# A change to a kernel

A Trainium2 kernel in raw Bass. Each change is traced through the code before it is run; then its result is given, and at the end why.

## The inputs

From the reference program:

~~~python
kernel_name = 'mk_seq_postln_d1_jaxref_r8_97cdf3'
_drawn_inputs = setup_inputs
def setup_inputs(seed: int=0):
    np.random.seed(seed)
    _w = jnp.asarray
    def _L0_attn_setup():
        import jax, jax.numpy as jnp
        import numpy as np
        D = 128
        B, L = (4, 1024)
        EPS = 1e-06
        key = jax.random.key(seed)
        ks = jax.random.split(key, 5)
        scale = 0.02
        X = jax.random.normal(ks[0], (B, L, D), dtype=jnp.float32)
        Wq = jax.random.normal(ks[1], (D, D), dtype=jnp.float32) * scale
        Wk = jax.random.normal(ks[2], (D, D), dtype=jnp.float32) * scale
        Wv = jax.random.normal(ks[3], (D, D), dtype=jnp.float32) * scale
        Wc = jax.random.normal(ks[4], (D, D), dtype=jnp.float32) * scale
        return {'X': X, 'Wq': Wq, 'Wk': Wk, 'Wv': Wv, 'Wc': Wc}
    _L0_attn_in = _L0_attn_setup()
    def _L0_ffn_setup():
        import jax, jax.numpy as jnp
        import numpy as np
        B, S, D, F, E, TOP_K = (4, 256, 128, 512, 8, 2)
        LN_EPS = 1e-05
        key = jax.random.key(seed)
        ks = jax.random.split(key, 4)
        sc = lambda fan_in: 1.0 / np.sqrt(fan_in)
        return {'x': jax.random.normal(ks[0], (B, S, D), jnp.float32), 'W1': jax.random.normal(ks[1], (E, D, F), jnp.float32) * sc(D), 'b1': jnp.zeros((E, F), jnp.float32), 'W2': jax.random.normal(ks[2], (E, F, D), jnp.float32) * sc(F), 'b2': jnp.zeros((E, D), jnp.float32), 'Wr': jax.random.normal(ks[3], (D, E), jnp.float32) * sc(D), 'br': jnp.zeros((E,), jnp.float32), 'gamma': jnp.ones((D,), jnp.float32), 'beta': jnp.zeros((D,), jnp.float32)}
    _L0_ffn_in = _L0_ffn_setup()
    _d = {'L0_attn_X': _L0_attn_in['X'], 'L0_attn_Wq': _L0_attn_in['Wq'], 'L0_attn_Wk': _L0_attn_in['Wk'], 'L0_attn_Wv': _L0_attn_in['Wv'], 'L0_attn_Wc': _L0_attn_in['Wc'], 'L0_ffn_W1': _L0_ffn_in['W1'], 'L0_ffn_b1': _L0_ffn_in['b1'], 'L0_ffn_W2': _L0_ffn_in['W2'], 'L0_ffn_b2': _L0_ffn_in['b2'], 'L0_ffn_Wr': _L0_ffn_in['Wr'], 'L0_ffn_br': _L0_ffn_in['br'], 'L0_ffn_gamma': _L0_ffn_in['gamma'], 'L0_ffn_beta': _L0_ffn_in['beta']}
    _x0 = _d['L0_attn_X']
    _d['L0_attn_X'] = jax.random.normal(jax.random.fold_in(jax.random.key(seed), 1), (8, 256, 128), dtype=_x0.dtype)
    del _x0
    return _d
def setup_inputs(seed=0):
    import zlib
    import numpy as np
    out = dict(_drawn_inputs(seed))
    spreads = {'L0_ffn_b1': (0.0, 0.341),
     'L0_ffn_b2': (0.0, 0.278),
     'L0_ffn_br': (0.0, 0.1),
     'L0_ffn_gamma': (1.0, 0.2),
     'L0_ffn_beta': (0.0, 0.1)}
    factors = {'L0_attn_Wq': 8.0, 'L0_attn_Wk': 8.0, 'L0_attn_Wv': 8.0, 'L0_attn_Wc': 8.0}
    for name, (base, spread) in spreads.items():
        noise = np.random.default_rng([zlib.crc32(name.encode()), seed]).standard_normal(out[name].shape)
        drawn = base * np.exp(spread * noise) if base else spread * noise
        out[name] = jnp.asarray(drawn.astype(out[name].dtype))
    for name, factor in factors.items():
        out[name] = (out[name] * factor).astype(out[name].dtype)
    return out
~~~

## The kernel

This version passes the check below. Parts that the changes do not touch are left out, as marked.

~~~python
import concourse.bass as bass
from concourse import mybir
from contextlib import ExitStack
F32 = mybir.dt.float32
U32 = mybir.dt.uint32
ALU = mybir.AluOpType
ACT = mybir.ActivationFunctionType
AX = mybir.AxisListType
ATTN_EPS = 1e-6
LN_EPS = 1e-5
TOP_K = 2
def attention_free_moe_block(nc, xt_d, x_d, wkvqc_d, w1b_d, w2_d, b2_d, wr_d, rows_d, ident_d, out_d):
    B, S, D = x_d.shape
    E = w1b_d.shape[0]
    NF = w2_d.shape[2] // D
    F = NF * D
    NT = S // 128
    GB = 512 // S
    G, GS = B // GB, GB * S
    P = G + GB - 1
    WARM = 3
# ... lines 22 to 27 stand in the diff
        def psum(name, shape, dt=F32):
            return ctx.enter_context(nc.psum_tensor(name, shape, dt))
        def sem(name):
            return ctx.enter_context(nc.semaphore(name))
        xt = sb("xt", [D, B * S])
# ... lines 33 to 37 left out
        ident = sb("ident", [128, 128])
        ones = sb("ones", [128, S])
# ... lines 40 to 46 stand in the diff
        k_exp = sb("k_exp", [D, B * S])
        v_sb = sb("v_sb", [D, B * S])
        q_tanh = sb("q_tanh", [D, B * S])
        k_sum = [sb(f"k_sum{p}", [D, S]) for p in range(R)]
        k_inv = [sb(f"k_inv{p}", [D, S]) for p in range(R)]
        kv = [sb(f"kv{p}", [D, S]) for p in range(R)]
        kv_sum = [sb(f"kv_sum{p}", [D, S]) for p in range(R)]
        kv_gate = [sb(f"kv_gate{p}", [D, S]) for p in range(R)]
        o_t = [sb(f"o_t{p}", [D, S]) for p in range(R)]
        res1 = [sb(f"res1_{p}", [128, NT, D]) for p in range(R)]
# ... lines 57 to 81 left out
        y = [sb(f"y_{p}", [128, NT, D]) for p in range(2)]
        z = sb("z", [128, NT, D])
# ... lines 84 to 95 stand in the diff
        kvq_ps = [bank[0:3], bank[5:8]]
        first_kvq_ps = [[bank[3][:, 0:S], bank[4][:, 0:S], bank[2][:, 0:S]],
                        [bank[0][:, 0:S], bank[1][:, 0:S], bank[2][:, S:2 * S]]]
        warm_ps = bank[2][:, 0:S]
        attn_ps = bank[3][:, 0:S]
        x1t_ps = bank[4][:, 0:S]
# ... lines 102 to 108 stand in the diff
        in_x = [sem(f"in_x{n}") for n in range(2)]
        in_small = sem("in_small")
        const_ok = sem("const_ok")
# ... lines 112 to 117 left out
        q_tanh_ok = sem("q_tanh_ok")
# ... lines 119 to 122 left out
        kv_gate_ok = sem("kv_gate_ok")
        o_t_ok = sem("o_t_ok")
# ... lines 125 to 135 stand in the diff
        x1t_in_ps = sem("x1t_in_ps")
        x1_t_ok = sem("x1_t_ok")
# ... lines 138 to 150 left out
        w1_in = [sem(f"w1_in{s}") for s in range(R * TOP_K)]
        w2_in = [sem(f"w2_in{s}") for s in range(R * TOP_K)]
        b2_in = [sem(f"b2_in{s}") for s in range(R * TOP_K)]
        h_in_ps = sem("h_in_ps")
        h_ok = sem("h_ok")
        out_in_ps = sem("out_in_ps")
# ... lines 157 to 159 left out
        x1_b2_ok = sem("x1_b2_ok")
        x1_beta_ok = sem("x1_beta_ok")
        y0_ok = sem("y0_ok")
        y_ok = sem("y_ok")
        y_last_ok = sem("y_last_ok")
        z_ok = sem("z_ok")
        zg_ok = sem("zg_ok")
        u_ok = sem("u_ok")
        center_ok = sem("center_ok")
        fin_last_ok = sem("fin_last_ok")
        fin_ok = sem("fin_ok")
        out_dma = [sem(f"out_dma{p}") for p in range(2)]
# ... lines 172 to 177 stand in the diff
                sp.dma_start(xt[:, b * S:(b + 1) * S], xt_d[:, b * S:(b + 1) * S]).then_inc(in_xt[b], 16)
            for g in range(1, G):
                sp.dma_start(xt[:, g * GS:(g + 1) * GS], xt_d[:, g * GS:(g + 1) * GS]
                             ).then_inc(in_xt[pieces(GB * g) - 1], 16)
                if g == 1:
                    sp.dma_start(x_tok[:, 0:GB * NT, :], x_d[0:GB].rearrange("b (j t) d -> t (b j) d", t=128)).then_inc(in_x[0], 16)
# ... lines 184 to 186 left out
            sp.dma_start(x_tok[:, GB * NT:, :], x_d[GB:].rearrange("b (j t) d -> t (b j) d", t=128)).then_inc(in_x[1], 16)
            def fetch(b):
                sp.wait_ge(top_i_ok, b + 1)
                if b >= R:
                    sp.wait_ge(out_in_ps, TOP_K * (b - R + 1))
                    sp.wait_ge(x1_b2_ok, b - R + 1)
# ... lines 193 to 204 left out
            def store(b):
                if b < B - 1:
                    sp.wait_ge(fin_ok, b + 1)
                else:
                    sp.wait_ge(fin_last_ok, 1)
                sp.dma_start(out_d[b, :, :].rearrange("(j t) d -> t j d", t=128),
# ... lines 211 to 219 stand in the diff
        @block.tensor
        def _(pe):
            def project_first(b, n, ready):
                pe.wait_ge(in_xt[b], 16)
                pe.matmul(first_kvq_ps[b][n], wkvqc[:, n * D:(n + 1) * D], xt[:, b * S:(b + 1) * S], start=True,
                          stop=True).then_inc(ready, 1)
            def project(g, n, ready, read):
                if g >= 2:
                    pe.wait_ge(read, pieces(GB * (g - 2) + 1))
                pe.wait_ge(in_xt[pieces(GB * g) - 1], 16)
                pe.matmul(kvq_ps[g % 2][n][:, :], wkvqc[:, n * D:(n + 1) * D], xt[:, g * GS:(g + 1) * GS],
                          start=True, stop=True).then_inc(ready, 1)
# ... lines 232 to 240 left out
            def attn_out(b):
# ... lines 242 to 244 left out
                else:
                    pe.wait_ge(res1_ok, b)
                for t in range(NT):
                    mm = pe.matmul(attn_ps[:, t * D:(t + 1) * D], o_t[b % R][:, t * 128:(t + 1) * 128], wc_half[:, :],
                                   start=True, stop=True)
                mm.then_inc(attn_in_ps, 1)
            def transpose_x1(b):
# ... lines 252 to 256 left out
                for t in range(NT):
                    mm = pe.transpose(x1t_ps[:, t * 128:(t + 1) * 128], x1[b % R][:, t, :], ident[:, :])
                mm.then_inc(x1t_in_ps, 1)
            def router(b):
                pe.wait_ge(x1_t_ok, b + 1)
                pe.matmul(logit_ps, x1_sum[b % R][:, 0:1].to_broadcast([D, 128]), wr[:, :], start=True,
                          stop=True).then_inc(logit_in_ps, 1)
            def up(b, k, chunks=range(NF)):
                s = TOP_K * (b % R) + k
                if 0 in chunks:
                    pe.wait_ge(w1_in[s], 16 * (b // R + 1))
                    if b == 0:
                        pe.wait_ge(v_ok, pieces(GB * (G - 2 + k)))
                    else:
                        pe.wait_ge(h_ok, TOP_K * (b - 1) + k + 1)
                for c in chunks:
                    mm = pe.matmul(h_ps[k][c // 2][:, (c % 2) * S:(c % 2 + 1) * S], w1b[s][:, c * D:(c + 1) * D],
                                   x1_t[b % R][:, :], start=True, stop=True)
                    if c % 2:
                        mm.then_inc(h_in_ps, 1)
            def down(b, k):
# ... lines 278 to 290 stand in the diff
            def down_last(b):
                k = TOP_K - 1
                s = TOP_K * (b % R) + k
                pe.wait_ge(w2_in[s], 16 * (b // R + 1))
                pe.wait_ge(h_ok, TOP_K * (b + 1))
                pe.wait_ge(y_ok, b)
                for t in range(NT):
                    for c in range(NF):
                        mm = pe.matmul(last_out_ps[t], h_t[k][:, c, t * 128:(t + 1) * 128], w2[s][:, c, :],
                                       start=(c == 0), stop=(c == NF - 1))
                    mm.then_inc(last_out_in_ps, 1)
            pe.wait_ge(const_ok, 1)
# ... lines 303 to 310 left out
            pe.wait_ge(q_tanh_ok, 1)
# ... lines 312 to 319 left out
            project_k(3)
            router(0)
# ... lines 322 to 348 stand in the diff
            act.dma_start(wkvqc[:, 0:D], wkvqc_d[:, 0:D]).then_inc(in_k, 16)
            act.dma_start(wkvqc[:, D:4 * D], wkvqc_d[:, D:4 * D]).then_inc(in_vqc, 16)
            def columns_and_source(p, n):
                if p < GB:
                    return slice(p * S, (p + 1) * S), first_kvq_ps[p][n]
                g = p - GB + 1
                return slice(g * GS, (g + 1) * GS), kvq_ps[g % 2][n][:, :]
            def exp_k(p):
                act.wait_ge(k_in_ps, p + 1)
                to, source = columns_and_source(p, 0)
                nc.scalar.activation(k_exp[:, to], source, ACT.Exp).then_inc(k_exp_ok, 1)
            def copy_v(p):
                act.wait_ge(v_in_ps, p + 1)
                to, source = columns_and_source(p, 1)
                nc.scalar.copy(v_sb[:, to], source).then_inc(v_ok, 1)
            def tanh_q(p):
                act.wait_ge(q_in_ps, p + 1)
# ... lines 366 to 379 stand in the diff
                nc.scalar.activation(x1_t[b % R][:, :], x1t_ps, ACT.Identity,
                                     accum_out=x1_sum[b % R][:, :]).then_inc(x1_t_ok, 1)
            def gelu(b, k):
                q = TOP_K * b + k
                if b >= 1:
                    act.wait_ge(out_in_ps, q - 1)
                for c in range(NF):
                    if c % 2 == 0:
                        act.wait_ge(h_in_ps, NF // 2 * q + c // 2 + 1)
# ... lines 389 to 391 left out
            def router_tanh8(b):
                act.wait_ge(neg_half_top_ok, b + 1)
                nc.scalar.activation(th8[b % R][:, :], top[b % R][:, :], ACT.Tanh, bias=neg_half_top[b % R][:, :],
                                     scale=0.5).then_inc(th8_ok, 1)
            def router_tanh2(b):
                act.wait_ge(gap_ok, b + 1)
# ... lines 398 to 407 stand in the diff
                if b >= 2:
                    act.wait_ge(out_dma[b % 2], 16 * (b // 2))
                norm(2, u[b % 2], fin[b % 2], b, fin_ok)
# ... lines 411 to 419 left out
            act.wait_ge(const_ok, 3)
            nc.scalar.activation(gelu_warm[:, :], ones[:, 0:1], ACT.Gelu)
            tanh_q(P - 2)
            copy_v(P - 1)
            norm1(1)
# ... lines 425 to 461 stand in the diff
                return a[:, b * S:(b + 1) * S]
            def sum_keys(b):
                dve.wait_ge(k_exp_ok, pieces(b))
                nc.vector.tensor_tensor_scan(k_sum[b % R][:, :], ones[:, :], cols(k_exp, b), ATTN_EPS, ALU.mult,
                                             ALU.add).then_inc(k_sum_ok, 1)
            def invert_keys(b):
                dve.wait_ge(k_sum_ok, b + 1)
                nc.vector.reciprocal(k_inv[b % R][:, :], k_sum[b % R][:, :]).then_inc(k_inv_ok, 1)
            def sum_kv(b):
                dve.wait_ge(kv_ok, b + 1)
                nc.vector.tensor_tensor_scan(kv_sum[b % R][:, :], ones[:, :], kv[b % R][:, :], 0.0, ALU.mult,
                                             ALU.add).then_inc(kv_sum_ok, 1)
            def gate_kv(b):
                dve.wait_ge(q_tanh_ok, pieces(b))
                dve.wait_ge(kv_sum_ok, b + 1)
                nc.vector.scalar_tensor_tensor(out=kv_gate[b % R][:, :], in0=cols(q_tanh, b), scalar=1.0,
                                               in1=kv_sum[b % R][:, :], op0=ALU.add,
                                               op1=ALU.mult).then_inc(kv_gate_ok, 1)
            def attend(b):
                dve.wait_ge(kv_gate_ok, b + 1)
                dve.wait_ge(k_inv_ok, b + 1)
                nc.vector.tensor_tensor(o_t[b % R][:, :], kv_gate[b % R][:, :], k_inv[b % R][:, :],
                                        ALU.mult).then_inc(o_t_ok, 1)
            def add_x(b):
                dve.wait_ge(attn_in_ps, b + 1)
# ... lines 487 to 504 stand in the diff
                                               op0=ALU.mult, op1=ALU.add).then_inc(logits_ok, 1)
            def sort_logits(b):
                dve.wait_ge(logits_ok, b + 1)
                nc.vector.max(top[b % R][:, :], logits[b % R][:, :]).then_inc(top_ok, 1)
            def find_experts(b):
                dve.wait_ge(top_ok, b + 1)
                nc.vector.max_index(top_i[b % R][:, :], top[b % R][:, :], logits[b % R][:, :]).then_inc(top_i_ok, 1)
            def below_top(b):
                nc.vector.tensor_scalar(neg_half_top[b % R][:, :], top[b % R][:, 0:1], -0.5, None,
                                        ALU.mult).then_inc(neg_half_top_ok, 1)
            def exp_denominator(b):
                dve.wait_ge(th8_ok, b + 1)
                nc.vector.tensor_scalar(den8[b % R][:, :], th8[b % R][:, :], -1.0, 1.0, ALU.mult,
                                        ALU.add).then_inc(den8_ok, 1)
            def exp_inverse(b):
                dve.wait_ge(den8_ok, b + 1)
                nc.vector.reciprocal(inv8[b % R][:, :], den8[b % R][:, :]).then_inc(inv8_ok, 1)
            def exp_gap(b):
                dve.wait_ge(inv8_ok, b + 1)
                nc.vector.tensor_tensor(gap[b % R][:, :], inv8[b % R][:, 0:2], inv8[b % R][:, 1::-1],
                                        ALU.subtract).then_inc(gap_ok, 1)
            def exp_sum(b):
                dve.wait_ge(inv8_ok, b + 1)
                nc.vector.tensor_scalar(exp8[b % R][:, :], inv8[b % R][:, :], 2.0, -float(E), ALU.mult, ALU.add,
                                        accum_out=sum8[b % R][:, :]).then_inc(sum8_ok, 1)
            def exp_sum_inverse(b):
                dve.wait_ge(sum8_ok, b + 1)
                nc.vector.reciprocal(isum8[b % R][:, :], sum8[b % R][:, :]).then_inc(isum8_ok, 1)
            def top_weights(b):
                dve.wait_ge(th2_ok, b + 1)
                nc.vector.tensor_scalar(w_top[b % R][:, :], th2[b % R][:, :], 0.5, 0.5, ALU.mult,
# ... lines 536 to 547 stand in the diff
            def combine_last(b, t):
                dve.wait_ge(y0_ok, b + 1)
# ... lines 550 to 560 stand in the diff
                                        ALU.add).then_inc(u_ok, 1)
# ... lines 562 to 588 stand in the diff
                                                       scalar=scale[:, t:t + 1],
                                                       in1=x1_beta[b % R][:, t, :], op0=ALU.mult, op1=ALU.add)
# ... lines 591 to 605 stand in the diff
            sum_keys(0)
            invert_keys(0)
            sum_kv(0)
            gate_kv(0)
            attend(0)
            sum_keys(1)
# ... lines 612 to 621 stand in the diff
            dve.wait_ge(in_small, 48)
            add_br(0)
            sum_kv(2)
# ... lines 625 to 731 stand in the diff
            def k_times_v(b):
                pool.wait_ge(k_exp_ok, pieces(b))
                pool.wait_ge(v_ok, pieces(b))
                if b >= R:
# ... lines 736 to 748 stand in the diff
                    s = TOP_K * (b % R) + k
                    pool.wait_ge(b2_in[s], 16 * (b // R + 1))
                    m = nc.gpsimd.tensor_scalar(b2w[k][:, :], b2[s][:, :], w_top[b % R][:, k:k + 1], 1.0, ALU.mult,
                                                ALU.mult)
                m.then_inc(b2w_ok, 1)
                pool.wait_ge(b2w_ok, b + 1)
                nc.gpsimd.tensor_tensor(b2c[:, :], b2w[0][:, :], b2w[1][:, :], ALU.add).then_inc(b2c_ok, 1)
            def add_b2(b):
                pool.wait_ge(b2c_ok, b + 1)
                pool.wait_ge(x1_ok, b + 1)
                nc.gpsimd.tensor_tensor(x1_b2[b % R][:, :, :], x1[b % R][:, :, :],
                                        b2c[:, :].unsqueeze(1).to_broadcast([128, NT, D]), ALU.add
                                        ).then_inc(x1_b2_ok, 1)
            def add_beta(b):
                pool.wait_ge(x1_ok, b + 1)
                nc.gpsimd.tensor_tensor(x1_beta[b % R][:, :, :], x1[b % R][:, :, :],
                                        beta_row.unsqueeze(1).to_broadcast([128, NT, D]), ALU.add
                                        ).then_inc(x1_beta_ok, 1)
            def scale_gamma(b):
                pool.wait_ge(z_ok, b + 1)
                nc.gpsimd.tensor_tensor(zg[:, :, :], z[:, :, :], gamma_row.unsqueeze(1).to_broadcast([128, NT, D]),
                                        ALU.mult).then_inc(zg_ok, 1)
# ... lines 771 to 806 stand in the diff
    from concourse.bass_utils import run_bass_kernel_spmd as _run
    X = _np.asarray(inputs["L0_attn_X"])
    W1, W2 = _np.asarray(inputs["L0_ffn_W1"]), _np.asarray(inputs["L0_ffn_W2"])
    B, S, D = X.shape
    E, _, F = W1.shape
    NF = F // D
# ... lines 813 to 831 left out
~~~

## The check

Each version is built for the chip and then run in the instruction-level simulator with its race detector on. The run must end, and the outputs must be finite and agree with the reference within bounds. A version can fail by a data race, a semaphore race, a deadlock, NaN or inf, wrong values, a read of memory that it has not written, or a refusal by the build. The simulator fills memory that was never written with NaN and refuses most reads of bytes that still belong to an earlier tile.

## Change 1, to the kernel above

~~~diff
--- before.py
+++ after.py
@@ -22,6 +22,7 @@
     R = 4
     assert D == 128 and S == 256 and B % 2 == 0 and B >= 6
     DVE_NORM2 = B - 2
+    GROUP_LAG = (0, 4, 5)
     with ExitStack() as ctx:
         def sb(name, shape, dt=F32):
             return ctx.enter_context(nc.sbuf_tensor(name, shape, dt))
@@ -40,7 +41,7 @@
         gelu_warm = sb("gelu_warm", [128, 1])
         sqrt_warm = sb("sqrt_warm", [128, 1])
         eps_col = sb("eps_col", [128, 1])
-        neg_half = sb("neg_half", [128, NT])
+        neg_half = sb("neg_half", [128, 3, NT])
         br_row = rows[:, 0:E]
         gamma_row = rows[:, E:E + D]
         beta_row = rows[:, E + D:E + 2 * D]
@@ -84,12 +85,13 @@
         zg = sb("zg", [128, NT, D])
         u = [sb(f"u_{p}", [128, NT, D]) for p in range(2)]
         fin = [sb(f"fin{p}", [128, NT, D]) for p in range(2)]
-        stats = [[sb(f"stats{n}_{p}", [128, NT, 6]) for p in range(R)] for n in range(3)]
-        mv = [[sb(f"mv{n}_{p}", [128, NT, 2]) for p in range(R)] for n in range(3)]
-        var_eps = [[sb(f"var_eps{n}_{p}", [128, NT]) for p in range(R)] for n in range(3)]
-        neg_mean = [[sb(f"neg_mean{n}_{p}", [128, NT]) for p in range(R)] for n in range(3)]
-        rstd = [[sb(f"rstd{n}_{p}", [128, NT]) for p in range(R)] for n in range(3)]
-        shift = [[sb(f"shift{n}_{p}", [128, NT]) for p in range(R)] for n in range(3)]
+        stats = [sb(f"stats{p}", [128, 3, NT, 3]) for p in range(R)]
+        var_eps = [sb(f"var_eps{p}", [128, 3, NT]) for p in range(R)]
+        neg_mean = [sb(f"neg_mean{p}", [128, 3, NT]) for p in range(R)]
+        rstd = [sb(f"rstd{p}", [128, 3, NT]) for p in range(R)]
+        shift = [sb(f"shift{p}", [128, 3, NT]) for p in range(R)]
+        last_stats = [sb(f"last_stats{n}", [128, NT, 3]) for n in range(3)]
+        last_neg_mean = [sb(f"last_neg_mean{n}", [128, NT]) for n in range(3)]
         std = [sb(f"std{n}", [128, NT]) for n in range(3)]
         last_rstd = [sb(f"last_rstd{n}", [128, NT]) for n in range(3)]
         bank = [psum(f"bank{n}", [128, 512]) for n in range(8)]
@@ -102,7 +104,7 @@
         logit_ps = bank[4][:, S:S + E]
         h_ps = [bank[0:2], bank[5:7]]
         out_ps = [bank[2], bank[7]]
-        last_out_ps = [out_ps[0][:, 0:D], h_ps[0][0][:, 0:D]]
+        last_out_ps = [out_ps[1][:, 0:D], h_ps[0][0][:, 0:D]]
         in_k = sem("in_k")
         in_vqc = sem("in_vqc")
         in_xt = [sem(f"in_xt{n}") for n in range(P)]
@@ -125,11 +127,11 @@
         attn_in_ps = sem("attn_in_ps")
         res1_ok = sem("res1_ok")
         stats_ok = [sem(f"stats_ok{n}") for n in range(3)]
-        mv_ok = [sem(f"mv_ok{n}") for n in range(3)]
-        neg_mean_ok = [sem(f"neg_mean_ok{n}") for n in range(3)]
-        eps_ok = [sem(f"eps_ok{n}") for n in range(3)]
-        rstd_ok = [sem(f"rstd_ok{n}") for n in range(3)]
-        shift_ok = [sem(f"shift_ok{n}") for n in range(3)]
+        eps_ok = sem("eps_ok")
+        neg_mean_ok = sem("neg_mean_ok")
+        rstd_ok = sem("rstd_ok")
+        shift_ok = sem("shift_ok")
+        last_neg_mean_ok = [sem(f"last_neg_mean_ok{n}") for n in range(3)]
         std_ok = [sem(f"std_ok{n}") for n in range(3)]
         last_rstd_ok = [sem(f"last_rstd_ok{n}") for n in range(3)]
         x1_ok = sem("x1_ok")
@@ -172,6 +174,9 @@
         block = ctx.enter_context(nc.Block())
         def pieces(b):
             return b + 1 if b < GB else b // GB + GB
+        def members(g):
+            own = [(n, g - GROUP_LAG[n]) for n in range(3)]
+            return [(n, b) for n, b in own if 0 <= b < (B if n == 0 else B - 1)]
         @block.sync
         def _(sp):
             for b in range(GB):
@@ -211,9 +216,9 @@
                              fin[b % 2][:, :, :]).then_inc(out_dma[b % 2], 16)
             for b in range(B):
                 fetch(b)
-                if b >= 3:
-                    store(b - 3)
-            for b in range(B - 3, B):
+                if b >= 5:
+                    store(b - 5)
+            for b in range(B - 5, B):
                 store(b)
             for p in range(2):
                 sp.wait_ge(out_dma[p], 16 * (B // 2))
@@ -278,13 +283,13 @@
                 s = TOP_K * (b % R) + k
                 pe.wait_ge(w2_in[s], 16 * (b // R + 1))
                 pe.wait_ge(h_ok, TOP_K * b + k + 1)
-                if k == 0 and b < 2:
-                    pe.wait_ge(q_tanh_ok, pieces(GB * (G - 2 + b)))
-                if k == 0 and b >= 2:
-                    pe.wait_ge(y_ok, b - 1)
+                if b == 0:
+                    pe.wait_ge(q_tanh_ok, pieces(GB * (G - 2 + k)))
+                else:
+                    pe.wait_ge(y0_ok if k == 0 else y_ok, b)
                 for t in range(NT):
                     for c in range(NF):
-                        mm = pe.matmul(out_ps[b % 2][:, k * S + t * D:k * S + (t + 1) * D],
+                        mm = pe.matmul(out_ps[k][:, t * D:(t + 1) * D],
                                        h_t[k][:, c, t * 128:(t + 1) * 128], w2[s][:, c, :],
                                        start=(c == 0), stop=(c == NF - 1))
                 mm.then_inc(out_in_ps, 1)
@@ -322,27 +327,24 @@
             attn_out(1)
             project_q(2)
             project_v(3)
-            attn_out(2)
             project_q(3)
             transpose_x1(1)
-            up(0, 0, range(0, NF // 2))
             router(1)
-            up(0, 0, range(NF // 2, NF))
-            for b in range(B):
-                if 0 < b and b + 2 < B:
-                    transpose_x1(b + 2)
-                up(b, 1)
-                if b == 0:
-                    transpose_x1(b + 2)
+            for b in range(-1, B):
+                if b >= 0:
+                    up(b, 1)
                 if b + 3 < B:
                     attn_out(b + 3)
-                down(b, 0)
-                if b + 2 < B:
-                    router(b + 2)
+                if b >= 0:
+                    down(b, 0)
                 if b + 1 < B:
                     up(b + 1, 0)
-                if b < B - 1:
+                if b + 3 < B:
+                    transpose_x1(b + 3)
+                if 0 <= b < B - 1:
                     down(b, 1)
+                if b + 3 < B:
+                    router(b + 3)
             down_last(B - 1)
         @block.scalar
         def _(act):
@@ -366,14 +368,16 @@
                 to, source = columns_and_source(p, 2)
                 nc.scalar.activation(q_tanh[:, to], source, ACT.Tanh, scale=0.5).then_inc(q_tanh_ok, 1)
             def norm(n, src, dst, b, done):
-                act.wait_ge(shift_ok[n], b + 1)
+                g = b + GROUP_LAG[n]
+                act.wait_ge(shift_ok, g + 1)
                 for t in range(NT):
-                    a = nc.scalar.activation(dst[:, t, :], src[:, t, :], ACT.Identity, bias=shift[n][b % R][:, t:t + 1],
-                                             scale=rstd[n][b % R][:, t:t + 1])
+                    a = nc.scalar.activation(dst[:, t, :], src[:, t, :], ACT.Identity,
+                                             bias=shift[g % R][:, n, t:t + 1], scale=rstd[g % R][:, n, t:t + 1])
                 a.then_inc(done, 1)
             def norm1(b):
                 if b >= R:
                     act.wait_ge(x1_beta_ok, b - R + 1)
+                    act.wait_ge(x1_b2_ok, b - R + 1)
                 norm(0, res1[b % R], x1[b % R], b, x1_ok)
             def evacuate_x1t(b):
                 act.wait_ge(x1t_in_ps, b + 1)
@@ -398,10 +402,10 @@
                 act.wait_ge(isum8_ok, b + 1)
                 nc.scalar.activation(th2[b % R][:, :], gap[b % R][:, :], ACT.Tanh,
                                      scale=isum8[b % R][:, :]).then_inc(th2_ok, 1)
-            def root(n, b):
-                act.wait_ge(mv_ok[n], NT * (b + 1))
-                nc.scalar.activation(std[n][:, :], mv[n][b % R][:, :, 1], ACT.Sqrt, bias=eps_col[:, :]
-                                     ).then_inc(std_ok[n], 1)
+            def root(n):
+                act.wait_ge(stats_ok[n], B)
+                nc.scalar.activation(std[n][:, :], last_stats[n][:, :, 2], ACT.Sqrt, bias=eps_col[:, :],
+                                     scale=1.0 / D).then_inc(std_ok[n], 1)
             def norm2(b):
                 norm(1, y[b % 2], z, b, z_ok)
             def norm3(b):
@@ -425,37 +429,27 @@
             tanh_q(P - 1)
             evacuate_x1t(1)
             router_tanh8(0)
-            gelu(0, 0)
-            norm1(2)
-            router_tanh8(1)
-            for b in range(B + 1):
-                if 0 < b and b + 2 < B:
-                    evacuate_x1t(b + 2)
-                if b == B - 1:
-                    router_tanh2(b)
-                if b < B:
+            for b in range(-1, B + 1):
+                if 0 <= b < B:
                     gelu(b, 1)
-                if 1 < b < B - 1:
-                    norm3(b - 2)
-                if b == 0:
-                    evacuate_x1t(b + 2)
-                if b < B - 1:
-                    router_tanh2(b)
-                if 0 < b and b - 1 < DVE_NORM2:
-                    norm2(b - 1)
-                if b > 1 and b == B - 1:
-                    norm3(b - 2)
-                    nc.scalar.activation(sqrt_warm[:, :], ones[:, 0:1], ACT.Sqrt)
-                if b == B:
-                    root(1, b - 1)
-                    norm3(b - 2)
-                    root(2, b - 1)
+                if b + 2 < B:
+                    router_tanh8(b + 2)
+                if b + 1 < B:
+                    router_tanh2(b + 1)
                 if b + 3 < B:
                     norm1(b + 3)
                 if b + 1 < B:
                     gelu(b + 1, 0)
-                if b + 2 < B:
-                    router_tanh8(b + 2)
+                if b + 3 < B:
+                    evacuate_x1t(b + 3)
+                if 1 <= b and b - 1 < DVE_NORM2:
+                    norm2(b - 1)
+                if b >= 2:
+                    norm3(b - 2)
+                if b == B - 1:
+                    nc.scalar.activation(sqrt_warm[:, :], ones[:, 0:1], ACT.Sqrt)
+            root(1)
+            root(2)
         @block.vector
         def _(dve):
             def cols(a, b):
@@ -487,18 +481,21 @@
                 dve.wait_ge(in_x[0 if b < GB else 1], 16)
                 nc.vector.tensor_tensor(res1[b % R][:, :, :], attn_ps.rearrange("p (j d) -> p j d", d=D),
                                         x_tok[:, b * NT:(b + 1) * NT, :], ALU.add).then_inc(res1_ok, 1)
-            def tile_stats(n, src, b, ready):
-                dve.wait_ge(ready, b + 1)
-                for t in range(NT):
-                    nc.vector.bn_stats(stats[n][b % R][:, t, :], src[:, t, :]).then_inc(stats_ok[n], 1)
-            def aggregate(n, b):
-                for t in range(NT):
-                    dve.wait_ge(stats_ok[n], NT * b + t + 1)
-                    nc.vector.bn_aggr(mv[n][b % R][:, t, :], stats[n][b % R][:, t, :]).then_inc(mv_ok[n], 1)
-            def prepare_norm(n, b):
-                dve.wait_ge(mv_ok[n], NT * (b + 1))
-                nc.vector.tensor_scalar(var_eps[n][b % R][:, :], mv[n][b % R][:, :, 1], LN_EPS, None, ALU.add).then_inc(eps_ok[n], 1)
-                negate_mean(n, b)
+            def pair_stats(n, src, b, ready, count):
+                dve.wait_ge(ready, count)
+                g = b + GROUP_LAG[n]
+                to = last_stats[n][:, :, :] if n > 0 and b == B - 1 else stats[g % R][:, n, :, :]
+                nc.vector.bn_stats(to.rearrange("p t s -> p (t s)"),
+                                   src[:, :, :].rearrange("p t d -> p d t")).then_inc(stats_ok[n], 1)
+            def prepare_norms(g):
+                own = members(g)
+                first, end = own[0][0], own[-1][0] + 1
+                for n, b in own:
+                    dve.wait_ge(stats_ok[n], b + 1)
+                nc.vector.tensor_scalar(var_eps[g % R][:, first:end, :], stats[g % R][:, first:end, :, 2], 1.0 / D, LN_EPS,
+                                        ALU.mult, ALU.add).then_inc(eps_ok, 1)
+                nc.vector.tensor_scalar(neg_mean[g % R][:, first:end, :], stats[g % R][:, first:end, :, 1], -1.0, None,
+                                        ALU.mult).then_inc(neg_mean_ok, 1)
             def add_br(b):
                 dve.wait_ge(logit_in_ps, b + 1)
                 nc.vector.scalar_tensor_tensor(out=logits[b % R][:, :], in0=logit_ps, scalar=1.0 / S, in1=br_row,
@@ -536,12 +533,13 @@
                                         ALU.add).then_inc(w_top_ok, 1)
             def combine_first(b):
                 dve.wait_ge(x1_b2_ok, b + 1)
-                dve.wait_ge(out_in_ps, TOP_K * (b + 1) if b < B - 1 else TOP_K * b + 1)
+                dve.wait_ge(out_in_ps, TOP_K * b + 1)
                 nc.vector.scalar_tensor_tensor(out=y0[:, :, :], in0=expert_out(b, 0), scalar=w_top[b % R][:, 0:1],
                                                in1=x1_b2[b % R][:, :, :], op0=ALU.mult,
                                                op1=ALU.add).then_inc(y0_ok, 1)
             def combine_second(b):
                 dve.wait_ge(y0_ok, b + 1)
+                dve.wait_ge(out_in_ps, TOP_K * (b + 1))
                 nc.vector.scalar_tensor_tensor(out=y[b % 2][:, :, :], in0=expert_out(b, 1),
                                                scalar=w_top[b % R][:, 1:2], in1=y0[:, :, :], op0=ALU.mult,
                                                op1=ALU.add).then_inc(y_ok, 1)
@@ -550,11 +548,8 @@
                 dve.wait_ge(last_out_in_ps, t + 1)
                 nc.vector.scalar_tensor_tensor(out=y[b % 2][:, t, :], in0=last_out_ps[t], scalar=w_top[b % R][:, 1:2],
                                                in1=y0[:, t, :], op0=ALU.mult, op1=ALU.add).then_inc(y_last_ok, 1)
-            def stats_last(b, t):
-                dve.wait_ge(y_last_ok, t + 1)
-                nc.vector.bn_stats(stats[1][b % R][:, t, :], y[b % 2][:, t, :]).then_inc(stats_ok[1], 1)
             def expert_out(b, k):
-                return out_ps[b % 2][:, k * S:(k + 1) * S].rearrange("p (j d) -> p j d", d=D)
+                return out_ps[k][:, 0:S].rearrange("p (j d) -> p j d", d=D)
             def add_x1(b):
                 dve.wait_ge(zg_ok, b + 1)
                 nc.vector.tensor_tensor(u[b % 2][:, :, :], zg[:, :, :], x1_beta[b % R][:, :, :],
@@ -562,27 +557,34 @@
             def invert_root(n):
                 dve.wait_ge(std_ok[n], 1)
                 nc.vector.reciprocal(last_rstd[n][:, :], std[n][:, :]).then_inc(last_rstd_ok[n], 1)
-            def negate_mean(n, b):
-                nc.vector.tensor_scalar(neg_mean[n][b % R][:, :], mv[n][b % R][:, :, 0], -1.0, None,
-                                        ALU.mult).then_inc(neg_mean_ok[n], 1)
-            def center_last(b):
-                dve.wait_ge(neg_mean_ok[1], b + 1)
+            def negate_last_mean(n):
+                dve.wait_ge(stats_ok[n], B)
+                nc.vector.tensor_scalar(last_neg_mean[n][:, :], last_stats[n][:, :, 1], -1.0, None,
+                                        ALU.mult).then_inc(last_neg_mean_ok[n], 1)
+            def center(b):
+                g = b + GROUP_LAG[1]
+                if b < B - 1:
+                    dve.wait_ge(neg_mean_ok, g + 1)
+                    minus = neg_mean[g % R][:, 1, :]
+                else:
+                    dve.wait_ge(last_neg_mean_ok[1], 1)
+                    minus = last_neg_mean[1][:, :]
                 for t in range(NT):
                     if b == B - 1 and t == 1:
                         invert_root(1)
-                    c = nc.vector.scalar_tensor_tensor(out=z[:, t, :], in0=y[b % 2][:, t, :],
-                                                       scalar=neg_mean[1][b % R][:, t:t + 1], in1=gamma_row,
-                                                       op0=ALU.add, op1=ALU.mult)
+                    c = nc.vector.scalar_tensor_tensor(out=z[:, t, :], in0=y[b % 2][:, t, :], scalar=minus[:, t:t + 1],
+                                                       in1=gamma_row, op0=ALU.add, op1=ALU.mult)
                 c.then_inc(center_ok, 1)
-            def scale_last(b):
+            def scale_center(b):
                 dve.wait_ge(center_ok, b - DVE_NORM2 + 1)
                 dve.wait_ge(x1_beta_ok, b + 1)
+                g = b + GROUP_LAG[1]
                 if b < B - 1:
-                    dve.wait_ge(rstd_ok[1], b + 1)
-                    scale = rstd[1][b % R]
+                    dve.wait_ge(rstd_ok, g + 1)
+                    scale = rstd[g % R][:, 1, :]
                 else:
                     dve.wait_ge(last_rstd_ok[1], 1)
-                    scale = last_rstd[1]
+                    scale = last_rstd[1][:, :]
                 dve.wait_ge(fin_ok, b - 1)
                 for t in range(NT):
                     c = nc.vector.scalar_tensor_tensor(out=u[b % 2][:, t, :], in0=z[:, t, :],
@@ -591,15 +593,15 @@
                 c.then_inc(u_ok, 1)
             def finish_last(b):
                 dve.wait_ge(last_rstd_ok[2], 1)
-                dve.wait_ge(neg_mean_ok[2], b + 1)
+                dve.wait_ge(last_neg_mean_ok[2], 1)
                 dve.wait_ge(out_dma[b % 2], 16 * (b // 2))
                 for t in range(NT):
-                    c = nc.vector.tensor_scalar(fin[b % 2][:, t, :], u[b % 2][:, t, :], neg_mean[2][b % R][:, t:t + 1],
+                    c = nc.vector.tensor_scalar(fin[b % 2][:, t, :], u[b % 2][:, t, :], last_neg_mean[2][:, t:t + 1],
                                                 last_rstd[2][:, t:t + 1], ALU.add, ALU.mult)
                 c.then_inc(fin_last_ok, 1)
             nc.vector.memset(ones[:, :], 1.0).then_inc(const_ok, 1)
             nc.vector.memset(eps_col[:, :], LN_EPS).then_inc(const_ok, 1)
-            nc.vector.memset(neg_half[:, :], -0.5).then_inc(const_ok, 1)
+            nc.vector.memset(neg_half[:, :, :], -0.5).then_inc(const_ok, 1)
             dve.wait_ge(in_vqc, 16)
             nc.vector.tensor_scalar(wc_half[:, :], wkvqc[:, 3 * D:4 * D], 0.5, None, ALU.mult).then_inc(wc_ok, 1)
             dve.wait_ge(const_ok, 3)
@@ -612,10 +614,9 @@
             sum_kv(1)
             sum_keys(2)
             add_x(0)
-            tile_stats(0, res1[0], 0, res1_ok)
-            aggregate(0, 0)
-            prepare_norm(0, 0)
+            pair_stats(0, res1[0], 0, res1_ok, 1)
             gate_kv(1)
+            prepare_norms(0)
             invert_keys(1)
             attend(1)
             invert_keys(2)
@@ -625,107 +626,70 @@
             sort_logits(0)
             add_x(1)
             find_experts(0)
-            tile_stats(0, res1[1], 1, res1_ok)
+            pair_stats(0, res1[1], 1, res1_ok, 2)
             gate_kv(2)
-            aggregate(0, 1)
             below_top(0)
-            prepare_norm(0, 1)
+            prepare_norms(1)
             attend(2)
-            sum_kv(3)
-            sum_keys(3)
-            add_x(2)
-            tile_stats(0, res1[2], 2, res1_ok)
-            aggregate(0, 2)
-            gate_kv(3)
-            prepare_norm(0, 2)
-            sum_keys(4)
             exp_denominator(0)
-            add_br(1)
             exp_inverse(0)
-            sort_logits(1)
             exp_gap(0)
-            find_experts(1)
-            below_top(1)
             exp_sum(0)
-            invert_keys(3)
-            attend(3)
-            for b in range(B + 1):
-                last, now, soon, attn, far = b - 1, b, b + 2, b + 3, b + 4
-                if now == B - 1:
-                    exp_sum_inverse(now)
-                if b > 0:
-                    combine_first(last)
-                if now < B - 1:
-                    exp_sum_inverse(now)
-                if now == B - 1:
-                    top_weights(now)
-                if 0 < b < B:
+            exp_sum_inverse(0)
+            for b in range(-1, B):
+                last, older, soon, attn, far = b - 1, b - 2, b + 2, b + 3, b + 4
+                if last >= 0:
                     combine_second(last)
-                if 0 < b < B:
-                    tile_stats(1, y[last % 2], last, y_ok)
-                    aggregate(1, last)
-                if 0 < b and far < B:
-                    sum_keys(far)
-                if now == B:
-                    combine_last(last, 0)
-                    stats_last(last, 0)
-                    tile_stats(2, u[(last - 1) % 2], last - 1, u_ok)
-                    combine_last(last, 1)
-                    aggregate(2, last - 1)
-                    stats_last(last, 1)
-                    aggregate(1, last)
-                    prepare_norm(2, last - 1)
-                if 0 < b < B:
-                    prepare_norm(1, last)
-                if now == B:
-                    dve.wait_ge(mv_ok[1], NT * B)
-                    negate_mean(1, last)
+                    pair_stats(1, y[last % 2], last, y_ok, last + 1)
+                if soon < B:
+                    add_br(soon)
+                    sort_logits(soon)
+                    find_experts(soon)
+                    below_top(soon)
+                if older >= 0:
+                    add_x1(older)
+                    pair_stats(2, u[older % 2], older, u_ok, older + 1)
                 if attn < B:
                     add_x(attn)
-                if attn < B:
-                    tile_stats(0, res1[attn % R], attn, res1_ok)
-                    aggregate(0, attn)
-                if now < B - 1:
-                    top_weights(now)
-                if attn < B:
-                    prepare_norm(0, attn)
+                    pair_stats(0, res1[attn % R], attn, res1_ok, attn + 1)
+                prepare_norms(b + 3)
+                if b + 1 < B:
+                    top_weights(b + 1)
+                if far < B:
+                    sum_keys(far)
+                if soon < B:
+                    exp_denominator(soon)
                 if far < B:
                     invert_keys(far)
                 if soon < B:
-                    add_br(soon)
+                    exp_inverse(soon)
                 if far < B:
                     sum_kv(far)
                 if soon < B:
-                    sort_logits(soon)
-                if b + 1 < B:
-                    exp_denominator(b + 1)
-                if soon < B:
-                    find_experts(soon)
-                    below_top(soon)
-                if 0 < b and last < DVE_NORM2:
-                    add_x1(last)
-                if last >= DVE_NORM2:
-                    center_last(last)
-                    scale_last(last)
-                if b + 1 < B:
-                    exp_inverse(b + 1)
+                    exp_gap(soon)
+                    exp_sum(soon)
                 if far < B:
                     gate_kv(far)
-                if 0 < b != B - 1:
-                    tile_stats(2, u[last % 2], last, u_ok)
-                    aggregate(2, last)
-                if b + 1 < B:
-                    exp_gap(b + 1)
+                if last == DVE_NORM2:
+                    center(last)
+                    scale_center(last)
+                if b >= 0:
+                    combine_first(b)
+                if soon < B:
+                    exp_sum_inverse(soon)
                 if far < B:
                     attend(far)
-                if 0 < b < B - 1:
-                    prepare_norm(2, last)
-                if now == B:
-                    dve.wait_ge(mv_ok[2], NT * B)
-                    negate_mean(2, last)
-                    invert_root(2)
-                if b + 1 < B:
-                    exp_sum(b + 1)
+            pair_stats(2, u[(B - 2) % 2], B - 2, u_ok, B - 1)
+            prepare_norms(B - 2 + GROUP_LAG[2])
+            for t in range(NT):
+                combine_last(B - 1, t)
+            pair_stats(1, y[(B - 1) % 2], B - 1, y_last_ok, NT)
+            negate_last_mean(1)
+            center(B - 1)
+            scale_center(B - 1)
+            pair_stats(2, u[(B - 1) % 2], B - 1, u_ok, B)
+            negate_last_mean(2)
+            invert_root(2)
             finish_last(B - 1)
         @block.gpsimd
         def _(pool):
@@ -736,13 +700,16 @@
                     pool.wait_ge(kv_sum_ok, b - R + 1)
                 nc.gpsimd.tensor_tensor(kv[b % R][:, :], k_exp[:, b * S:(b + 1) * S], v_sb[:, b * S:(b + 1) * S],
                                         ALU.mult).then_inc(kv_ok, 1)
-            def rsqrt(n, b):
-                pool.wait_ge(eps_ok[n], b + 1)
-                nc.gpsimd.tensor_tensor(rstd[n][b % R][:, :], var_eps[n][b % R][:, :], neg_half[:, :], ALU.pow).then_inc(rstd_ok[n], 1)
-                pool.wait_ge(neg_mean_ok[n], b + 1)
-                pool.wait_ge(rstd_ok[n], b + 1)
-                nc.gpsimd.tensor_tensor(shift[n][b % R][:, :], neg_mean[n][b % R][:, :], rstd[n][b % R][:, :],
-                                        ALU.mult).then_inc(shift_ok[n], 1)
+            def rsqrt(g):
+                own = members(g)
+                first, end = own[0][0], own[-1][0] + 1
+                pool.wait_ge(eps_ok, g + 1)
+                nc.gpsimd.tensor_tensor(rstd[g % R][:, first:end, :], var_eps[g % R][:, first:end, :],
+                                        neg_half[:, first:end, :], ALU.pow).then_inc(rstd_ok, 1)
+                pool.wait_ge(neg_mean_ok, g + 1)
+                pool.wait_ge(rstd_ok, g + 1)
+                nc.gpsimd.tensor_tensor(shift[g % R][:, first:end, :], neg_mean[g % R][:, first:end, :],
+                                        rstd[g % R][:, first:end, :], ALU.mult).then_inc(shift_ok, 1)
             def weigh_b2(b):
                 pool.wait_ge(w_top_ok, b + 1)
                 for k in range(TOP_K):
@@ -771,36 +738,21 @@
             k_times_v(0)
             k_times_v(1)
             pool.wait_ge(const_ok, 3)
-            rsqrt(0, 0)
+            rsqrt(0)
             k_times_v(2)
-            k_times_v(3)
-            rsqrt(0, 1)
+            rsqrt(1)
             pool.wait_ge(in_small, 48)
-            rsqrt(0, 2)
-            for b in range(B + 1):
+            for b in range(-1, B + 1):
+                if b >= 2 and b - 2 < DVE_NORM2:
+                    scale_gamma(b - 2)
+                if b + 1 < B:
+                    add_beta(b + 1)
                 if b + 4 < B:
                     k_times_v(b + 4)
-                if b == B - 1:
-                    weigh_b2(b)
-                if 0 < b < B:
-                    rsqrt(1, b - 1)
-                if b == B - 1:
-                    add_b2(b)
-                if b < B - 1:
-                    add_beta(b)
-                if 0 < b and b - 1 < DVE_NORM2:
-                    scale_gamma(b - 1)
-                if b + 3 < B:
-                    rsqrt(0, b + 3)
-                if b < B - 1:
-                    weigh_b2(b)
-                    add_b2(b)
-                if b == B - 1:
-                    add_beta(b)
-                if b == B:
-                    rsqrt(2, b - 2)
-                if 0 < b < B - 1:
-                    rsqrt(2, b - 1)
+                rsqrt(b + 3)
+                if b + 1 < B:
+                    weigh_b2(b + 1)
+                    add_b2(b + 1)
 def kernel(**inputs):
     import numpy as _np
     import concourse.bacc as _bacc
~~~

### Trace

1. Hunks in order:
- `GROUP_LAG`, and `neg_half` becomes [128,3,NT].
- Per-norm statistics become `stats`, `var_eps`, `neg_mean`, `rstd`, `shift`, indexed `[g % R][:, n]`, plus `last_*` tiles.
- `last_out_ps[0]` moves from bank 2 to bank 7.
- `eps_ok`, `neg_mean_ok`, `rstd_ok`, `shift_ok` become single semaphores counted by group.
- SP stores lag by 5.
- `down` gives bank 2 to k=0 and bank 7 to k=1.
- PE loop starts at -1; ACT `norm`, `norm1`, `root` and loop change.
- DVE gets `pair_stats`, `prepare_norms`, `center`, `scale_center` and a new loop.
- Pool gets grouped `rsqrt` and a new loop.

2. Sizes: B=8, S=256, NT=2, GB=2, G=4, P=5, R=4. The new tiles are tens of bytes per partition, so space is no concern.

3. Groups. `members(g)` takes n=0 at g, n=1 at g-4, n=2 at g-5. DVE prepares 0, 1, then `b + 3` for b=-1..7 (2..10), then 11. Pool runs 0, 1, then b+3 for b=-1..8 (2..11). Both give twelve. g=4 has n=0,1; g=5..7 all three; g=8..10 n=1,2; g=11 only n=2, b=6. Each set is contiguous, so `first:end` covers no unwritten slice. In trip b, `last`+4, `older`+5 and `attn` all equal b+3, and the three `pair_stats` calls precede `prepare_norms(b + 3)`.

4. `bn_stats` reads `"p t d -> p d t"`: even positions are tile 0, odd ones tile 1. Six outputs fill [NT,3], used as (count, mean, sum of squared deviations): column 1 negated, column 2 times 1/D. With the even/odd record each half has exactly 128=D elements, so that scaling is right, and `root` uses `scale=1.0 / D` consistently. The input is 256 elements with a permuted free pattern, still partition-first. The Trainium skill does not say the record format; this remains a modest open point.

5. Does a group slot get overwritten early? DVE writes `var_eps[(b+3)%4]`, last read by Pool for group b-1. `combine_first(b-1)` waited `x1_b2_ok` >= b; `add_b2(b-1)` waited `x1_ok` >= b, and `norm1(b-1)` waited `shift_ok` >= b. Ordered. For `rstd`/`shift`, Pool writes group b+3 over b-1, whose readers on ACT are `norm1(b-1)`, `norm2(b-5)`, `norm3(b-6)`. Pool's preceding `scale_gamma(b-2)` waited for `norm2(b-2)`, later than all three on ACT, whose queue the Trainium skill's PSUM page calls strict FIFO. At Pool trip 8, group 11 replaces 7: `scale_gamma(5)` in trip 7 covers `norm2(3)` and `norm3(2)`.

6. Banks 2 and 7. `down(0,0)` waits `q_tanh_ok` >= pieces(4)=4 (group 2, bank 2); `down(0,1)` waits pieces(6)=5 (group 3, bank 7). Later, k=0 waits `y0_ok` >= b, the bank 2 read of b-1; k=1 waits `y_ok` >= b, the bank 7 read. So while DVE runs `combine_first`, PE cannot start the next write there. `down_last` waits `y_ok` >= 7 for bank 7 and `h_ok` >= 16 for bank 0. `combine_last(0)` reads bank 7 while PE may write bank 0: distinct.

7. Counts on `out_in_ps`: `down(b,0)` gives 2b+1, `down(b,1)` 2b+2. `combine_first` waits 2b+1, `combine_second` 2b+2, `gelu` q-1. At b=7 only 15 is reached, and `combine_first(7)` asks 15.

8. x1 reuse: `norm1(b+3)` overwrites x1 of b-1, whose Pool readers are covered by `x1_beta_ok` and the added `x1_b2_ok` wait; the PE transpose was evacuated by ACT itself. x1_beta: `add_beta(b+1)` overwrites b-3, read by `add_x1(b-3)` in DVE trip b-1. Its own `x1_ok` wait does not reach that, but Pool's `rsqrt(b+2)` in trip b-1 waited `eps_ok` >= b+3, issued after `pair_stats(2)` waited `u_ok` for b-3. That closes it.

9. z, zg, u, y. `norm2(b-1)` writes z only after `shift_ok` for group b+3, which Pool issues after `scale_gamma(b-2)` in the same trip. `scale_gamma(b-2)` rewrites zg after `add_x1(b-3)`, by the same eps wait. `add_x1(b-2)` writes u over b-4: its `zg_ok` descends from `norm2(b-2)`, after `norm3(b-4)` on ACT. y of b-1 replaces b-3, whose `norm2` DVE saw through zg. DVE's z write in `center(6)` follows `add_x1(5)` with `zg_ok` >= 6.

10. Could the engines cycle? Trip -1: PE `attn_out(2)` needs `attend(2)` and `res1_ok` 2, both in DVE's prologue. DVE `add_br(1)` needs the PE prologue `router(1)`. ACT then does `router_tanh8(1)`, `router_tanh2(0)`, `norm1(2)` (group 2), `gelu(0,0)`, `evacuate_x1t(2)`; PE supplies `up(0,0)` before `transpose_x1(2)`. Pool `k_times_v(3)` comes before `rsqrt(2)`, and its `kv_ok` feeds `sum_kv(3)`.
Trip 3: `combine_second(2)` needs `down(2,1)` from PE trip 2; `add_x1(1)` needs `scale_gamma(1)`, ahead of Pool's `rsqrt(6)`; `add_x(6)` needs `attn_out(6)`, early in PE trip 3, with `attend(6)` from DVE trip 2. `router_tanh8(5)` follows `gelu(3,1)`, fed by `up(3,1)` at the head of PE's trip. `combine_first(3)` needs `down(3,0)`, whose y0 wait is for trip 2. No cycle.

11. Bank 4: `transpose_x1(b+3)` must follow `add_br(b+2)`. Its waits are left out and unaltered. Transpose/router order per block is preserved; the required `add_br` stands at the top of the same DVE trip, so such a wait can be met.

12. Stores: `norm3(2)` in ACT trip 4 needs store(0), behind `fetch(5)`. That needs `top_i_ok` 6 (DVE trip 3) and `out_in_ps` 4. `norm3(4)` in trip 6 needs store(2), behind `fetch(7)`: `top_i_ok` 8 from DVE trip 5 and `out_in_ps` 8 from PE trip 3. Both arrive.

13. Tail: prepare 11 waits `stats_ok[2]` >= 7, reached by b=0..6. `norm3(6)` gets `shift_ok` 12. `pair_stats(1)` waits `y_last_ok` 2 and makes `stats_ok[1]` 8, releasing `root(1)` and `negate_last_mean(1)`. `invert_root(1)` runs inside `center(7)`. `scale_center(7)` waits `fin_ok` 6, from `norm3(5)` before the roots. `finish_last` waits `out_dma[1]` 48, store(5), released by `fin_ok` 6.

14. No fault followed through. The riskiest new access is `add_beta(b+1)` reusing x1_beta without a direct wait, closed by `pool.wait_ge(eps_ok, g + 1)` of the preceding trip. The remaining doubt is the permuted `bn_stats` record and the unseen bank 4 wait. A pass is forecast.

Verdict before the run: it passes the check (chance of passing: 82 in 100).

### Result

The version passed the check. It also gave the right result on a Trainium2 chip.

## Why change 1 passed

A near version failed with a data race:

~~~text
PsumBankConflict: PSUM bank conflict (core 0): DVE READ(bank2) and the earlier PE WRITE(bank2) both use PSUM bank 2, partitions 0-31, and nothing orders them: the earlier instruction is PE instruction #65 and engine DVE is only synchronized with PE instructions through #51.
Prior Instruction I-601 :  PE Matmult out=[dt.float32@bank2_set+384:[[512, 128], [1, 128]]] in=[dt.float32@w2_1_set+384:[[512, 128], [1, 128]], dt.float32@h_t1_set+896:[[1024, 128], [1, 128]]] start_tensor_calc=False stop_tensor_calc=True tile_size=(128, 128) tile_position=(0, 0)  update:S[out_in_ps]++1
[cut]
~~~

From that version to this one:

~~~diff
--- before.py
+++ after.py
@@ -105,5 +105,5 @@
         h_ps = [bank[0:2], bank[5:7]]
         out_ps = [bank[2], bank[7]]
-        last_out_ps = [out_ps[0][:, 0:D], h_ps[0][0][:, 0:D]]
+        last_out_ps = [out_ps[1][:, 0:D], h_ps[0][0][:, 0:D]]
         in_k = sem("in_k")
         in_vqc = sem("in_vqc")
@@ -284,11 +284,11 @@
                 pe.wait_ge(w2_in[s], 16 * (b // R + 1))
                 pe.wait_ge(h_ok, TOP_K * b + k + 1)
-                if k == 0 and b < 2:
-                    pe.wait_ge(q_tanh_ok, pieces(GB * (G - 2 + b)))
-                if k == 0 and b >= 2:
-                    pe.wait_ge(y_ok, b - 1)
+                if b == 0:
+                    pe.wait_ge(q_tanh_ok, pieces(GB * (G - 2 + k)))
+                else:
+                    pe.wait_ge(y0_ok if k == 0 else y_ok, b)
                 for t in range(NT):
                     for c in range(NF):
-                        mm = pe.matmul(out_ps[b % 2][:, k * S + t * D:k * S + (t + 1) * D],
+                        mm = pe.matmul(out_ps[k][:, t * D:(t + 1) * D],
                                        h_t[k][:, c, t * 128:(t + 1) * 128], w2[s][:, c, :],
                                        start=(c == 0), stop=(c == NF - 1))
@@ -550,5 +550,5 @@
                                                in1=y0[:, t, :], op0=ALU.mult, op1=ALU.add).then_inc(y_last_ok, 1)
             def expert_out(b, k):
-                return out_ps[b % 2][:, k * S:(k + 1) * S].rearrange("p (j d) -> p j d", d=D)
+                return out_ps[k][:, 0:S].rearrange("p (j d) -> p j d", d=D)
             def add_x1(b):
                 dve.wait_ge(zg_ok, b + 1)
~~~

The riskiest place is the early `combine_first(b)`, which waits only for `TOP_K * b + 1`, so PE may still be running `down(b, 1)`. In this version `out_ps[k]` puts k=0 in bank 2 and k=1 in bank 7. `pe.wait_ge(y0_ok if k == 0 else y_ok, b)` then holds each bank's next writer until DVE has read it. `last_out_ps[0]` uses bank 7, clear of `combine_first(7)` on bank 2.

The near version had the same short wait with `out_ps[b % 2]`, so both experts shared a bank. Its message names a PE write at bank 2 +384, from `w2_1` and `h_t1`. That is k=1, t=1 (256 + 128), likely `down(0, 1)`, against a DVE read synchronised only through PE #51, likely `combine_first(0)`. The columns are disjoint, yet message and skill agree: the Trainium skill's PSUM page makes two engines in one bank and quadrant at once a collision, whatever the columns.

The kernel before the change shared the bank too. Its `combine_first` waited for `TOP_K * (b + 1)` when b < B - 1. For b=7 `last_out_ps[0]` was in bank 2 while `combine_first(7)` read bank 7. The passing version also ran correctly on the chip.

The trace in hindsight. The forecast was right. Step 6, with step 7's counts, decided it: banks 2 and 7 part the experts, and 15 is enough at b=7. Step 5 is false at one trip: "Pool's preceding `scale_gamma(b-2)` waited for `norm2(b-2)`" has no such call at b=1, where group 4 replaces group 0. There `add_b2(0)`, in Pool trip -1, had already waited for `x1_ok` >= 1, so `norm1(0)` had read the slot. The other recounted numbers hold. The pass and the chip run settle step 4's doubt about the `bn_stats` layout. Step 11 rested on left-out waits for bank 4.

To carry over. When a consumer's wait is cut from both matmul groups to the first, check that the second group writes another PSUM bank, and that each bank's next writer, the special last trip included, waits for that bank's own reader.
